# A change to a kernel

A Trainium2 kernel in raw Bass. Each change is traced through the code before it is run; then its result is given, and at the end why.

## The inputs

From the reference program:

~~~python
kernel_name = 'mk_decoder_postln_d1_seqx_r2_d645f7'
~~~

The reference program's inputs, by name, type and shape:

~~~text
x: float32 [32, 100, 512]
ctx_1024: float32 [32, 722, 512]
L0_attn_Wq: float32 [512, 512]
L0_attn_Wk: float32 [512, 512]
L0_attn_Wv: float32 [512, 512]
L0_attn_Wo: float32 [512, 512]
L0_attn_bo: float32 [512]
L0_attn_w: float32 [16]
L0_attn_v: float32 [16]
L0_xattn_Wq: float32 [512, 512]
L0_xattn_bq: float32 [512]
L0_xattn_Wk: float32 [512, 512]
L0_xattn_bk: float32 [512]
L0_xattn_Wv: float32 [512, 512]
L0_xattn_bv: float32 [512]
L0_xattn_Wo: float32 [512, 512]
L0_xattn_bo: float32 [512]
L0_ffn_w_gate: int32 [1536, 512]
L0_ffn_w_up: int32 [1536, 512]
L0_ffn_w_down: int32 [512, 1536]
~~~

## The kernel

This version passes the check below. Parts that the changes do not touch are left out, as marked.

~~~python
from contextlib import ExitStack
import math
import concourse.bass as bass
from concourse import mybir
B, T, S, D, H = 32, 100, 722, 512, 16
HD = D // H
F = 1536
P = 128
KD = D // P
KF = F // P
N = B * T
GT = 640
NG = N // GT
TT = GT // P
HALF = GT // 2
HALF_P = P // 2
QUADS = H // 4
QT = 4 * T
# ... lines 19 to 27 left out
I32 = mybir.dt.int32
# ... lines 29 to 31 left out
def wait(eng, sem, value):
    if isinstance(value, int) and value <= 0:
        return
    eng.wait_ge(sem, value)
def wait_apart(eng, sem, value, passed):
    wait(eng, sem, value)
    eng.sem_inc(passed, 1)
def later(g):
    return not isinstance(g, int) or g > 0
def col(base, width):
    return slice(base, base + width) if isinstance(base, int) else bass.ds(base, width)
def products(pe, out, terms, chunks, lhs, rhs):
    last = None
    for k in range(chunks):
        for n, (a, b) in enumerate(terms):
# ... lines 47 to 50 left out
class Split:
    def __init__(self, sb, name, shape):
        self.parts = [sb(name + "_high", shape, F32R), sb(name + "_low", shape, F32R)]
    def __getitem__(self, part):
        return self.parts[part]
# ... lines 56 to 59 left out
    def load(sp, which=every):
# ... lines 61 to 77 left out
def phase_self_attention(nc, sem, passed, xT, wq, wk, wv, w, v, v_d, o_d, x, bo, bq, x1_d, cq_d, raws, cross_w,
# ... lines 79 to 86 left out
    RING = 3
# ... lines 88 to 90 left out
    MOVES = BLOCKS * (BLOCKS - 1) // 2
    QU = KD * 2
# ... lines 93 to 98 stand in the diff
        def right(held, name, shape, dt=F32):
            return held.enter_context(nc.sbuf_tensor(name, shape, dt, side="right"))
        def unit_sb(name, shape, dt=F32):
            return right(of_units, "A_" + name, shape, dt)
        def out_sb(name, shape, dt=F32):
            return right(of_outputs, "C_" + name, shape, dt)
        def psum(name):
            return ctx.enter_context(nc.psum_tensor("A_" + name, [P, 512], F32))
        staging = [right(ctx, f"wstage{i}", [P, KD, D]) for i in range(2)]
        ident = cross_w("ident", [P, P], F32)
        minus_half = cross_w("minus_half", [P, 1], F32)
        largest = cross_w("biggest1", [P, 1], F32), cross_w("biggest_all", [P, 1], F32), cross_w("inexact", [P, 1], I32)
        W = [Split(unit_sb, n, [P, KD, D]) for n in ("wq", "wk", "wv")]
        wv_raw = unit_sb("wv_raw", [P, KD, D])
        xraw = unit_sb("xraw", [P, KD, GT])
        xs = [Split(unit_sb, f"x{i}", [P, KD, GT]) for i in range(2)]
# ... lines 115 to 121 stand in the diff
        turned = sb("turned", [P, BLOCKS, H, 32])
        pT = [wv_raw[:, :, :].rearrange("p k n -> p (k n)").rearrange("p (a h r) -> p a h r", a=BLOCKS, r=32),
              sb("pT", [P, BLOCKS, H, 32])]
# ... lines 125 to 130 stand in the diff
        ps_t, ps_o = psum("ps_t"), psum("ps_o")
        ps_a = [psum(f"ps_a{i}") for i in range(2)]
        ps_u = [*ps_a, ps_t]
# ... lines 134 to 139 left out
        next_loaded, consts = sem("A_next_loaded"), sem("A_consts")
        arg_done, arg_exp, rhat_step, rhat_done = (sem("A_" + n) for n in ("arg_done", "arg_exp", "rhat_step", "rhat_done"))
# ... lines 142 to 144 left out
        s_done, rel_done, max_done = (sem("A_" + n) for n in ("s_done", "rel_done", "max_done"))
        exp_done, inv_done, norm_done = (sem("A_" + n) for n in ("exp_done", "inv_done", "norm_done"))
# ... lines 147 to 153 stand in the diff
        def block_of(r):
            h = 0 if r < HALVES else 1
            r -= 0 if h == 0 else HALVES + 2
            return r // KD, r % KD, h
        def units_before(s):
            return min(TOTAL, BEFORE + -(-TOTAL * s // B))
# ... lines 160 to 165 stand in the diff
            return b - 2 if b > TWO_FROM else b - 1
        def in_ring(t):
# ... lines 168 to 170 left out
        def beyond(n):
            first = n * HALF // T * T
            return first + T - n * HALF if n % RING == 0 and 0 < first < n * HALF else 0
        def last_unit(b):
            g, r = divmod(b * T + T - 1, GT)
            return UNITS * g + (HALVES - 1 if r < HALF else 2 * HALVES + 1)
        assert units_before(LAST_UNITS) < units_before(LAST_UNITS + 1) == TOTAL
        for s in range(B):
            g, r = divmod(s * T + T - 1, GT)
            assert units_before(s) > last_unit(s)
            assert units_before(s + 1) > UNITS * g + V_UNIT[r // P]
        assert all(beyond(n) <= EXTRA for n in range(2 * NG))
# ... lines 183 to 189 stand in the diff
        rstd = [out_sb(f"rstd{i}", [P, 1]) for i in range(2)]
# ... lines 191 to 197 stand in the diff
        cross = [Split(cross_w, n, [P, KD, D]) for n in ("cross_wk", "cross_wv")]
        ctx_at = nc.sbuf_base
        ctx0 = Split(lambda n, shape, dt: nc.alloc_sbuf_tensor_at(n, shape, dt, offset=ctx_at + (n[-3:] == "low") * 4 * KD * S),
# ... lines 201 to 203 left out
        ps_y, ps_tx = ps_a, [ps_s[:, 0, :], ps_s[:, 1, :]]
        ps_q = [ps_s[:, 2, :], ps_s[:, 3, :], ps_t[:, :], ps_o[:, :]]
# ... lines 206 to 214 stand in the diff
        tx_done, th_done, tl_done = sem("C_t_done"), sem("C_th_done"), sem("C_tl_done")
        q_done, qf_done = sem("C_q_done"), sem("C_qf_done")
# ... lines 217 to 220 left out
        with nc.Block() as block:
            c_load, c_high, c_low = split_weights([r.rearrange("(k p) n -> p k n", p=P) for r in raws], norm_w + cross,
                                                  [t[:, :, :] for t in staging], w_loaded_c, w_high_c, w_low_c, present=2)
            @block.sync
            def _(sp):
                x_cols = xT.rearrange("(k p) t -> p k t", p=P)
                o_tiled = o_d.rearrange("(m p) t -> p m t", p=P)
                def load_x(g):
# ... lines 229 to 231 left out
                    sp.dma_start(xraw[:, :, :], x_cols[:, :, col(g * GT, GT)]).then_inc(x_loaded, 16)
                def store_unit(u):
                    g, r = divmod(u, UNITS)
                    if r in V_UNIT:
                        n = TT * g + V_UNIT.index(r)
                        sp.wait_ge(unit_out, u + 1)
                        sp.dma_start(v_d[col(n * P, P), :], v_out[n % V_RING]).then_inc(v_stored[n % V_RING], 16)
                def load_v(b):
# ... lines 240 to 242 left out
                    sp.dma_start(vs[b % 3][:, :], v_d[col(b * T, T), :]).then_inc(v_loaded[b % 3], 16)
# ... lines 244 to 253 left out
                                         own_turned(b)[32 * a:32 * (a + 1), j, :, :]).then_inc(moved, 16)
                def store_o(b):
# ... lines 256 to 268 stand in the diff
                      .then_inc(x1_stored, 16)
                def store_q(g):
                    for m in range(KD):
                        sp.wait_ge(qf_done, QU * g + 2 * (m + 1))
                        sp.dma_start(cq_d.rearrange("(m p) t -> p m t", p=P)[:, m, col(g * GT, GT)],
                                     qo[:, m, :]).then_inc(q_stored, 16)
                def load_ints(g):
                    for j, w in enumerate((w_gate, w_up, w_down)):
                        wait(sp, biggest_done, 3 * (g - 1) + j + 1)
                        if j < 2:
                            src, dst = w[col(g * P, P), :], ints[j][:, :]
                        else:
                            src = w[col(g * (KF // KD * P), KF // KD * P), :].rearrange("(a p) n -> p a n", p=P)
                            dst = ints[j][:, :].rearrange("p (a n) -> p a n", n=D)
                        sp.dma_start(dst, src).then_inc(int_loaded[j], 16)
                for h in range(2):
                    sp.dma_start(xraw[:, :, h * HALF:(h + 1) * HALF], x_cols[:, :, col(h * HALF, HALF)])\
# ... lines 286 to 292 left out
                for row, dst in ((w, wb), (v, vb)):
# ... lines 294 to 297 left out
                for m in range(4):
                    sp.dma_start(staging[0][HD * m:HD * (m + 1), :, :],
# ... lines 300 to 308 stand in the diff
                        store_unit(stored)
                        stored += 1
# ... lines 311 to 317 left out
                        move(s - 2)
                    if s == LAST_UNITS + 1:
# ... lines 320 to 328 stand in the diff
                        for i in range(2, TT):
                            first_outputs(i)
                    if s == LAST_UNITS + 3:
                        sp.dma_start(bo_b[:, :], bo.rearrange("(a n) -> a n", a=1).broadcast_to([P, D]))\
                          .then_inc(b_loaded, 16)
                        sp.dma_start(bq_c[:, :], bq).then_inc(b_loaded, 16)
                        first_x(0)
                        first_x(1)
                    if s == LAST_UNITS + 4:
# ... lines 338 to 345 left out
                sp.sem_inc(b_freed, 1)
# ... lines 347 to 362 left out
                              .then_inc(ctx0_loaded, 16)
                sp.wait_ge(x1_stored, 16 * NG)
# ... lines 365 to 371 stand in the diff
                                   base=0, pattern=[[-1, P]], channel_multiplier=1).then_inc(consts, 1)
                def split_x(g, k):
# ... lines 374 to 380 left out
                def normalise(b, half):
                    pool.wait_ge(inv_done, 2 * b + half + 1)
                    part = e[b % 2][0:T, HH * half:HH * (half + 1), 0:T]
                    pool.tensor_tensor(part, part, inv[:, half, :].unsqueeze(2).broadcast_to([T, HH, T]), ALU.mult)\
                        .then_inc(norm_done, 1)
                def copy_diagonal(b, splits):
# ... lines 387 to 390 left out
                    for a in range(BLOCKS):
                        rows = slice(32 * a, 32 * (a + 1))
# ... lines 393 to 400 stand in the diff
                    pool.memset(tile[:, :, :], 0.0).then_inc(cleared, 1)
                pool.memset(pT[1][:, :, :, :], 0.0).then_inc(cleared, 1)
                second = slice(HALF, GT)
# ... lines 404 to 412 left out
                pool.affine_select(out=rhat[:, :, :], in_=rhat[:, :, :], compare_op=ALU.is_ge, fill=-MASK,
                                   base=0, pattern=[[0, H], [-1, T]], channel_multiplier=1).then_inc(rhat_done, 1)
# ... lines 415 to 418 left out
                for s in range(1, B + 2):
                    if 2 <= s < TWO_FROM + 2:
                        copy_diagonal(s - 2, splits)
# ... lines 422 to 437 stand in the diff
                        wait(pool, x1_done, n - 1)
                        pool.tensor_tensor(rstd[n % 2][:, :], var_eps[n % 2][:, :], minus_half[:, :], ALU.pow)\
                            .then_inc(rstd_done, 1)
                        if i + 2 < TT:
                            add_bias(g, i + 2)
# ... lines 443 to 448 left out
            def _(act):
# ... lines 450 to 458 left out
                def table_exp(m):
                    if m == 0:
                        act.wait_ge(rows_loaded, 32)
                        act.activation(ev[:, :], vb[:, :], ACT.Exp).then_inc(arg_exp, 1)
                    act.wait_ge(arg_done, 2 + 4 * (m + 1))
                    heads = rhat[:, 4 * m:4 * m + 4, :]
                    act.activation(heads, heads, ACT.Exp).then_inc(arg_exp, 1)
                def take_unit(u):
                    g, r = divmod(u, UNITS)
                    act.wait_ge(unit_done, u + 1)
                    if r in V_UNIT:
                        n = TT * g + V_UNIT.index(r)
# ... lines 471 to 474 left out
                    half = 2 * g + h
                    wait(act, s_done, scored_before(half))
                    first = half % RING * HALF
                    if beyond(half):
                        act.activation(qk[which][:, m, RING * HALF:RING * HALF + beyond(half)],
                                       ps_u[u % 3][:, 0:beyond(half)], ACT.Copy)
                    act.activation(qk[which][:, m, first:first + HALF], ps_u[u % 3][:, 0:HALF], ACT.Copy).then_inc(unit_out, 1)
                def exps(b, half):
                    act.wait_ge(max_done, 2 * b + half + 1)
                    wait(act, inv_done, 2 * (b - 1) + half + 1)
                    for i in range(HH):
                        h = HH * half + i
                        head = e[b % 2][0:T, h, 0:T]
                        act.activation(head, head, ACT.Exp, bias=neg_max[:, b % 2, h:h + 1],
                                       accum_out=rowsum[:, half, i:i + 1]).then_inc(exp_done, 1)
                def take_result(b):
                    act.wait_ge(pv_done, b + 1)
                    wait(act, o_stored[b % 2], 16 * (b // 2))
                    act.activation(oo[b % 2][:, :, :], ps_o[:, :].rearrange("p (m t) -> p m t", m=QUADS)[:, :, 0:T],
# ... lines 494 to 500 stand in the diff
                    n = TT * g + i
                    act.wait_ge(tx_done, n + 1)
# ... lines 503 to 521 left out
                for s in range(B + 3):
                    b, c = s - 3, s - 1
                    for i in range(4):
                        if 0 <= c < B and i < 2:
                            exps(c, i)
                        for u in slot(s, i):
# ... lines 528 to 543 stand in the diff
                for g in range(NG):
                    for i in range(TT):
                        high_x1(g, i)
                    if g + 2 < NG:
                        for i in range(TT):
                            high_o(g + 2, i)
                    if g == 0:
                        act.wait_ge(b_freed, 1)
                        act.wait_ge(pv_done, B)
                        c_high(act, [2, 3])
# ... lines 554 to 558 left out
            def _(dve):
# ... lines 560 to 572 left out
                def table_arguments(m):
                    if m == 0:
# ... lines 575 to 585 stand in the diff
                    dve.wait_ge(arg_exp, m + 2)
                    if m == 0:
                        dve.tensor_scalar(ev[:, :], ev[:, :], 1.0, ISQ, ALU.add, ALU.mult).then_inc(rhat_step, 1)
                    dve.tensor_scalar(heads, heads, 1.0, None, ALU.add).then_inc(arg_done, 1)
                    dve.wait_ge(arg_done, ARGS + m + 1)
                    dve.reciprocal(heads, heads).then_inc(rhat_step, 1)
                    dve.wait_ge(rhat_step, done + 2)
                    for i in range(4):
                        h = 4 * i + m
                        last = dve.tensor_scalar(rhat[:, 4 * m + i, :], rhat[:, 4 * m + i, :], ev[:, h:h + 1], None, ALU.mult)
                    last.then_inc(rhat_step, 1)
                def scale(b):
                    dve.wait_ge(s_done, b + 1)
                    wait(dve, turn_done, 2 * (b - 1))
                    dve.scalar_tensor_tensor(
                        e[b % 2][0:T, :, 0:T].rearrange("p (a m) t -> p a m t", a=4),
                        ps_s[0:T, :, 0:QT].rearrange("p a (m t) -> p a m t", t=T), FLOOR,
                        rhat[:, :, :].rearrange("p (a m) t -> p a m t", a=4), ALU.max, ALU.mult).then_inc(rel_done, 1)
                def maximum(b, half):
                    heads = slice(HH * half, HH * (half + 1))
                    dve.wait_ge(rel_done, b + 1)
                    wait(dve, exp_done, H * (b - 2) + HH * (half + 1))
                    dve.tensor_reduce(neg_max[:, b % 2, heads], e[b % 2][0:T, heads, 0:T], AX.X, ALU.max, negate=True)\
                       .then_inc(max_done, 1)
                def invert_sums(b, half):
                    dve.wait_ge(exp_done, H * b + HH * (half + 1))
                    wait(dve, norm_done, 2 * (b - 1) + half + 1)
                    dve.reciprocal(inv[:, half, :], rowsum[:, half, :]).then_inc(inv_done, 1)
                def turn_blocks(b, half):
                    dve.wait_ge(norm_done, 2 * b + half + 1)
                    wait(dve, moved, 16 * MOVES * (turned_last_by(b) + 1))
                    wait(dve, diag_done, BLOCKS * (turned_last_by(b) + 1))
                    if b == TWO_FROM:
                        dve.wait_ge(unit_done, UNITS * (NG - 1))
                    dve.transpose(own_turned(b)[:, :, HH * half:HH * (half + 1), :].rearrange("p j h r -> p h j r"),
                                  e[b % 2][:, HH * half:HH * (half + 1), :].rearrange("p h (j r) -> p h j r", r=32))\
                       .then_inc(turn_done, 1)
# ... lines 623 to 629 stand in the diff
                    dve.wait_ge(rstd_done, n + 1)
                    if n == 0:
# ... lines 632 to 636 left out
                def norm_tile(g, i):
                    n = TT * g + i
                    s = n % 2
                    dve.wait_ge(y_done, n + 1)
                    dve.wait_ge(xb_done, n + 1)
                    wait(dve, x1_done, n - 1)
                    dve.tensor_tensor(r[s][:, :], ps_y[s][:, :], xb[:, i, :], ALU.add).then_inc(r_done, 1)
                    dve.wait_ge(r_done, n + 1)
                    dve.bn_stats(stats[s][:, :], r[s][:, :]).then_inc(stat_done, 1)
                    wait_apart(dve, stat_done, n + 1, passed)
                    dve.bn_aggr(mv[s][:, :], stats[s][:, :]).then_inc(mv_done, 1)
                    dve.wait_ge(mv_done, n + 1)
                    dve.tensor_scalar(var_eps[s][:, :], mv[s][:, 1:2], EPS, None, ALU.add).then_inc(eps_done, 1)
                    if i:
                        normalise(n - 1)
                    if i == TT - 1:
                        normalise(n)
# ... lines 654 to 672 left out
                def scale_q(g):
                    for u in range(QU):
# ... lines 675 to 680 left out
                        if u in TURN_AFTER and g + 2 < NG:
                            low_o(g + 2, TURN_AFTER[u])
# ... lines 683 to 699 left out
                dve.wait_ge(cleared, 3)
                for s in range(1, B + 2):
# ... lines 702 to 728 stand in the diff
                        if g + 1 < NG:
                            low_x1(g, i)
                            norm_tile(g + 1, i)
                    scale_q(g)
                    if g == 0:
                        c_low(dve, [2, 3])
            @block.tensor
            def _(pe):
                def unit(u):
# ... lines 738 to 746 left out
                    if r in V_UNIT:
                        i = V_UNIT.index(r)
# ... lines 749 to 758 left out
                def scores(b):
                    pe.wait_ge(unit_out, last_unit(b) + 1)
                    wait(pe, rel_done, b)
                    first = in_ring(b * T)
                    for m in range(QUADS):
                        for j in range(4):
                            r = slice(HD * j, HD * (j + 1))
                            last = pe.matmul(ps_s[0:T, j, m * T:(m + 1) * T], qk[0][r, m, first:first + T], qk[1][r, m, first:first + T],
                                             start=True, stop=True, tile_position=(HD * j, 0))
                    last.then_inc(s_done, 1)
                def weighted_sum(b):
                    pe.wait_ge(v_loaded[b % 3], 16 * (b // 3 + 1))
                    wait(pe, o_done, b)
# ... lines 772 to 779 left out
                def project_o(g, i):
                    n = TT * g + i
                    pe.wait_ge(o_low, n + 1)
                    wait(pe, r_done, n - 1)
                    products(pe, ps_y[n % 2][:, :], SPLIT, KD,
                             lambda a, k: os[a][:, k, i * P:(i + 1) * P],
                             lambda b, k: norm_w[0][b][:, k, :]).then_inc(y_done, 1)
                def transpose_x1(g, i):
# ... lines 788 to 790 left out
                    for k in range(KD):
                        last = pe.transpose(ps_tx[n % 2][:, k * P:(k + 1) * P], x1[:, i, k * P:(k + 1) * P],
                                            ident[:, :])
                    last.then_inc(tx_done, 1)
                def project_q(g):
                    pe.wait_ge(tl_done, TT * (g + 1))
                    for u in range(QU):
                        n, m, h = QU * g + u, u // 2, u % 2
                        wait(pe, qf_done, n - 3)
                        products(pe, ps_q[u % 4][:, 0:HALF], SPLIT, KD,
                                 lambda a, k: norm_w[1][a][:, k, m * P:(m + 1) * P],
                                 lambda b, k: turned_x1(g)[b][:, k, h * HALF:(h + 1) * HALF]).then_inc(q_done, 1)
# ... lines 803 to 815 stand in the diff
                pe.wait_ge(consts, 3)
                for s in range(B + 2):
                    for i in range(4):
                        for u in slot(s, i):
                            unit(u)
                        if i == (0 if s > LAST_UNITS else 2) and s < B:
                            scores(s)
                        if s > LAST_UNITS:
# ... lines 824 to 835 stand in the diff
                            transpose_x1(g, i)
                        if g + 1 < NG:
# ... lines 838 to 843 stand in the diff
    ST = -(-S // P)
    LAST = S - (ST - 1) * P
    PARTS = 3
    PART = -(-S // PARTS)
# ... lines 848 to 857 left out
    FULL = S - LAST
    THIRD = 32
# ... lines 860 to 872 left out
    with ExitStack() as ctx:
        W, ident, minus_half, biggest1, biggest_all, inexact, ctx0, q_stored = held
# ... lines 875 to 877 left out
        class Region:
            def __init__(self, start, end):
                self.at, self.end = start, end
            def __call__(self, name, shape, dt=F32):
                held = nc.alloc_sbuf_tensor_at(name, shape, dt, offset=self.at)
                self.at += -(-4 * math.prod(shape[1:]) // 32) * 32
                assert self.at <= self.end
# ... lines 885 to 890 left out
        cs = [ctx0, Split(inputs, "D_ctx1", [P, KD, S])]
# ... lines 892 to 894 left out
        tails = Split(inputs, "D_tails", [P, KD, 3 * P])
# ... lines 896 to 905 left out
        oo = [rest(f"D_o{i}", [P, QUADS, T]) for i in range(2)]
# ... lines 907 to 909 left out
        acts = Split(even, "E_acts", [P, KD, GT])
        acts_raw = Region(even.at - 4 * KD * GT, even.at)("E_acts_raw", [P, KD, GT])
        bo_b = even("E_bo_b", [P, D])
        middle = Region(raw_at, rest_at)
        wos = Split(middle, "E_wo", [P, KD, D])
# ... lines 915 to 926 left out
        first, odd = Region(low, even_at), Region(odd_at, raw_at)
        oraw = first("E_oraw", [P, KD, GT])
        x2 = first("E_x2", [P, TT, D])
        r["b"] = odd("E_r_b", [P, D])
        gated = [odd(f"E_gated{i}", [P, HALF]) for i in range(2)]
        early_at = first.at, odd.at
        hidden = Region(rest_at, nc.sbuf_usable_end)
        hs = Split(hidden, "E_hidden", [P, KF, GT])
        late_at = hidden.at
        def weights(name, dt):
            places = [Region(early_at[0], even_at)] * 2 + [Region(early_at[1], raw_at)] * (EARLY - 2)
            places += [Region(late_at, nc.sbuf_usable_end)] * (PIECES - EARLY)
            return [place(f"E_{name}{n}", [P, F], dt) for n, place in enumerate(places)]
        w_int, w_f32, w_f32r = weights("w_int", I32), weights("w_f32", F32), weights("w_f32r", F32R)
# ... lines 941 to 945 left out
        ps_t = [psum(f"E_ps_t{i}") for i in range(2)]
# ... lines 947 to 950 left out
        b_loaded, consts = sem("D_b_loaded"), sem("D_consts")
        c_loaded = [sem("D_c_loaded0"), sem("D_c_loaded1")]
        c_high, c_low = sem("D_c_high"), sem("D_c_low")
# ... lines 954 to 962 left out
        pv_done, o_done = sem("D_pv_done"), sem("D_o_done")
# ... lines 964 to 998 left out
        turn, unit_count, before = {}, {}, []
# ... lines 1000 to 1007 left out
        def wait_bank(pe, *item):
            if item[0] == "o" and item[1] >= TAIL:
                pe.wait_ge(k_done, KU * B)
                pe.wait_ge(v_done, values_taken(B))
                pe.wait_ge(o_done, item[1])
# ... lines 1013 to 1020 left out
            else:
                pe.wait_ge(o_done, b + 1)
# ... lines 1023 to 1027 left out
        o_loaded = sem("E_o_loaded")
        o_high, o_low = sem("E_o_high"), sem("E_o_low")
# ... lines 1030 to 1061 left out
        with nc.Block() as block:
            @block.sync
            def _(sp):
                c_rows = ctxT.rearrange("b (k p) t -> b p k t", p=P)
                o_rows = o_d.rearrange("(m p) t -> p m t", p=P)
                q_rows = cq_d.rearrange("(m p) t -> p m t", p=P)
                def load_ctx(b, k):
                    wait(sp, c_low, KD * b + k - 1)
                    sp.dma_start(craw[k % 2][:, :], c_rows[b, :, k, :]).then_inc(c_loaded[k % 2], 16)
                def load_tails(q):
# ... lines 1072 to 1075 left out
                    for i in range(3):
                        first, end = FULL + THIRD * i, min(FULL + THIRD * (i + 1), S)
                        sp.dma_start(tails_raw[:, :, (i + 1) * P - THIRD:(i + 1) * P - THIRD + end - first],
                                     c_rows[4 * q + 5, :, :, first:end]).then_inc(t_loaded, 16)
                def load_q(b):
                    wait(sp, q_done, QUADS * b)
                    sp.dma_start(qraw[:, :, :], q_rows[:, :, col(b * T, T)]).then_inc(q_loaded, 16)
                def store(b):
                    sp.wait_ge(o_done, QUADS * (b + 1))
                    sp.dma_start(o_rows[:, :, col(b * T, T)], oo[b % 2][:, :, :]).then_inc(stored[b % 2], 16)
# ... lines 1086 to 1093 left out
                eo_rows = o_d.rearrange("(k p) t -> p k t", p=P)
                def load_o(g):
                    if later(g):
                        sp.wait_ge(o_low, split_before(g))
                    sp.dma_start(oraw[:, :, :], eo_rows[:, :, col(g * GT, GT)]).then_inc(o_loaded, 16)
# ... lines 1099 to 1112 left out
                def load_first_outputs():
                    sp.wait_ge(u_done, max(unit_count[i] for i in unit_count if i[1] == B - 2))
                    sp.wait_ge(c_low, KD * B)
                    sp.dma_start(wo_raw[:, :, :], wo.rearrange("(k p) n -> p k n", p=P)).then_inc(wo_loaded, 16)
                    for par in range(2):
                        sp.wait_ge(stored[par], 16 * (GT * 2 // T // 2 + 1))
                    sp.dma_start(acts_raw[:, :, :], eo_rows[:, :, 0:GT]).then_inc(o_loaded, 16)
# ... lines 1120 to 1122 left out
                sp.dma_start(bk_c[:, :], bk).then_inc(b_loaded, 16)
                sp.dma_start(bv_c[:, :], bv).then_inc(b_loaded, 16)
# ... lines 1125 to 1154 left out
                for i in range(TT):
                    sp.dma_start(first_x1[i][:, :], x1_d[col(i * P, P), :]).then_inc(x1_loaded[i % 2], 16)
# ... lines 1157 to 1188 left out
            def _(pool):
# ... lines 1190 to 1199 left out
                def split_piece(b, k):
# ... lines 1201 to 1203 left out
                    pool.tensor_copy(cs[b % 2][0][:, k, :], craw[k % 2][:, :]).then_inc(c_high, 1)
                    pool.wait_ge(c_high, KD * b + k + 1)
                    pool.tensor_tensor(cs[b % 2][1][:, k, :], craw[k % 2][:, :],
                                       cs[b % 2][0][:, k, :].bitcast(F32), ALU.subtract).then_inc(c_low, 1)
# ... lines 1208 to 1218 left out
                def add_bias(g, i):
                    if later(g):
                        pool.wait_ge(x1_loaded[i % 2], 16 * slot_count(g, i) + 16)
                    else:
                        pool.wait_ge(x1_loaded[i % 2], 16 * slot_count(1, i % 2))
                    rows = x1_rows(g, i)
                    pool.tensor_tensor(rows, rows, bo_b[:, :], ALU.add).then_inc(x1b_done, 1)
# ... lines 1226 to 1246 left out
                def body(g):
                    low_h(g)
                    for i in range(TT):
                        add_bias(g + 1, i)
# ... lines 1251 to 1254 left out
                for i in range(2):
                    pool.memset(fourth[i][:, :], 0.0).then_inc(consts, 1)
                    pool.memset(e[i][:, :, S:ST * P], 0.0).then_inc(consts, 1)
                    pool.memset(vs[i][:, ST - 1, :], 0.0).then_inc(consts, 1)
                pool.memset(qs[:, :, :, :], 0.0).then_inc(consts, 1)
                pool.wait_ge(consts, 8)
# ... lines 1261 to 1263 left out
                for s in range(-PAIRS, MAIN):
# ... lines 1265 to 1272 left out
                    if s >= MAIN - 2:
                        for k in range(2):
                            low_of(acts, acts_raw, o_high, 2 * (s - MAIN + 2) + k, o_low)
                pool.wait_ge(bo_loaded, 16)
                for i in range(3):
                    add_bias(0, i)
# ... lines 1279 to 1281 left out
                add_bias(0, 3)
# ... lines 1283 to 1287 left out
                add_bias(0, 4)
# ... lines 1289 to 1294 left out
            def _(act):
                def take_keys(b, u):
                    m, (first, end) = u // 2, HALVES[u % 2]
                    act.wait_ge(u_done, unit_count["k", b, u])
                    wait(act, s_done, QUADS * (b - 1) + m + 1)
                    act.activation(ks[:, m, first:end], bank("k", b, u)[:, 0:end - first], ACT.Identity,
                                   bias=bk_c[:, m:m + 1]).then_inc(k_done, 1)
                def take_values(b, i):
# ... lines 1303 to 1307 left out
                    if shares(b) and i == ST - 1:
                        q, j = of_four(b)
                        first = THIRD * j
                        size = min(THIRD, LAST - first)
                        act.activation(fourth[q % 2][first:first + size, :],
# ... lines 1313 to 1332 left out
                act.sem_inc(c_high, KD)
                act.wait_ge(q_stored, 64 * NG)
                act.wait_ge(consts, 8)
                act.wait_ge(b_loaded, 32)
# ... lines 1337 to 1353 left out
                def high_o(g):
                    act.wait_ge(o_loaded, 16 * g + 16)
                    if later(g):
                        act.wait_ge(gu_done, HU * g)
                    for i in range(TT):
                        cols = slice(i * P, (i + 1) * P)
                        act.activation(acts[0][:, :, cols], oraw[:, :, cols], ACT.Copy).then_inc(o_high, 1)
# ... lines 1361 to 1430 left out
            def _(dve):
                def maximum(n):
                    dve.wait_ge(s_done, n // 4 + 1)
                    wait(dve, exp_done, n - 3)
                    dve.tensor_reduce(neg_max[:, n % 4:n % 4 + 1], parts_of(n), AX.XY, ALU.max, negate=True)\
                       .then_inc(max_done, 1)
# ... lines 1437 to 1440 left out
                def turn_blocks(s, h):
                    quad = s // 2
                    dve.wait_ge(norm_done[h], s + 1)
                    if quad > 1:
                        dve.wait_ge(moved_sem(quad - 2), moved_count(quad - 2))
                    dve.transpose(turned[quad % 2][:, :, 2 * (s % 2) + h, :].rearrange("p j (t r) -> p t j r", r=32),
                                  e[s % 2][:, h, :].rearrange("p (t j r) -> p t j r", j=BLOCKS, r=32))\
                       .then_inc(turn_done, 1)
                def take_result(quad):
# ... lines 1450 to 1453 left out
                    dve.tensor_scalar(oo[b % 2][:, m, :], bank("o", quad, 0)[:, 0:T], bv_c[:, m:m + 1], None, ALU.add)\
                       .then_inc(o_done, 1)
                dve.sem_inc(c_low, KD)
                dve.tensor_reduce(biggest1[:, :], biggest[:, :], AX.X, ALU.max).then_inc(all_max, 1)
                dve.memset(of_head[:, :, PARTS - 1, PART - 1:PART], FAR).then_inc(consts, 1)
                dve.wait_ge(b_loaded, 32)
                dve.wait_ge(consts, 8)
# ... lines 1461 to 1504 left out
                def low_o(g):
                    for i in range(TT):
                        cols = slice(i * P, (i + 1) * P)
                        dve.wait_ge(o_high, split_before(g) + i + 1)
                        dve.wait_ge(o_loaded, 16 * g + 16)
                        dve.tensor_tensor(acts[1][:, :, cols], oraw[:, :, cols], acts[0][:, :, cols].bitcast(F32),
                                          ALU.subtract).then_inc(o_low, 1)
# ... lines 1512 to 1574 left out
            def _(pe):
                def keys_unit(b, u):
                    m, (first, end) = u // 2, HALVES[u % 2]
                    if u == 0:
                        pe.wait_ge(c_low, KD * (b + 1))
                    wait_bank(pe, "k", b, u)
                    products(pe, bank("k", b, u)[:, 0:end - first], SPLIT, KD,
                             lambda a, k: W[0][a][:, k, m * P:(m + 1) * P],
                             lambda a, k: cs[b % 2][a][:, k, first:end]).then_inc(u_done, 1)
# ... lines 1584 to 1596 left out
                def scores(quad):
                    b, m = quad // QUADS, quad % QUADS
                    if quad == 0:
                        pe.wait_ge(consts, 8)
# ... lines 1601 to 1603 left out
                    def part(j, a):
                        first, end = a * PART, min(a * PART + PART, S)
# ... lines 1606 to 1635 left out
                def project_o(g, i):
                    n = TT * g + i
                    if later(g):
                        pe.wait_ge(o_low, split_before(g) + i + 1)
                    elif i == 0:
                        pe.wait_ge(o_low, KD)
                        pe.wait_ge(wo_low, KD)
                        pe.wait_ge(k_done, KU * B)
                        pe.wait_ge(v_done, values_taken(B))
                        pe.wait_ge(o_done, TAIL)
                    wait(pe, sum_done["a"], n)
                    products(pe, ps_y[:, :], SPLIT, KD, lambda a, k: acts[a][:, k, i * P:(i + 1) * P],
                             lambda a, k: wos[a][:, k, :]).then_inc(y_done, 1)
# ... lines 1649 to 1656 left out
                def feed_forward(w, view):
# ... lines 1658 to 1678 left out
                    def down(g, i, out=ps_d):
                        n = TT * g + i
                        if not later(g) and i == 0:
                            pe.wait_ge(int_done, PIECES)
                            pe.wait_ge(o_done, QUADS * B)
# ... lines 1684 to 1732 left out
def build_decoder(nc, x, xT, ctxT, a_wq, a_wk, a_wv, a_wo, a_bo, a_w, a_v,
                  x_wq, x_bq, x_wk, x_bk, x_wv, x_bv, x_wo, x_bo, w_gate, w_up, w_down, out):
    with ExitStack() as ctx:
        def sem(name):
            return ctx.enter_context(nc.semaphore(name))
# ... lines 1738 to 1741 left out
        o_d, x1_d = dram("self_o", [D, N]), dram("x1", [N, D])
        cq_d, co_d = dram("cross_q", [D, N]), dram("cross_o", [D, N])
        biggest = ctx.enter_context(nc.sbuf_tensor("biggest", [P, 3], F32))
        with ExitStack() as outer:
            def cross_w(name, shape, dt):
                return outer.enter_context(nc.sbuf_tensor(name, shape, dt))
            held = phase_self_attention(nc, sem, passed, xT, a_wq, a_wk, a_wv, a_w, a_v, v_d, o_d, x, a_bo,
# ... lines 1749 to 1781 left out
~~~

## The check

Each version is built for the chip and then run in the instruction-level simulator with its race detector on. The run must end, and the outputs must be finite and agree with the reference within bounds. A version can fail by a data race, a semaphore race, a deadlock, NaN or inf, wrong values, a read of memory that it has not written, or a refusal by the build. The simulator fills memory that was never written with NaN and refuses most reads of bytes that still belong to an earlier tile. The race detector takes semaphore waits and drains, with what follows from them, as order. Queue order serves between TensorE's matmuls and transposes, except in the row-tile case below; on another engine it does not order a compute instruction's write after an earlier compute instruction's read, whatever the distance. It also counts as data races, when nothing orders them, two engines on one PSUM bank and 32-partition quadrant, reads included; two matmuls from different row tiles of one tiling mode into one bank and quadrant; and two Pool instructions in which different Q7 cores both read or both write the same 16 partitions, the cores being counted from each operand's start partition. A wait on an engine's compute instruction covers its earlier compute instructions. Most reads of SBUF or PSUM bytes last written under another tensor's name are refused, padding included.

## Change 1, to the kernel above

~~~diff
--- before.py
+++ after.py
@@ -93,6 +93,8 @@
     TURN_AFTER = {0: 0, 2: 1, 3: 2, 5: 3, 6: 4}
     LAST_UNITS = 28
     TWO_FROM = 25
+    WO_STEP = (25, 26, LAST_UNITS, LAST_UNITS + 1)
+    FIRST_TILES = (range(2), range(2, TT))
     with ExitStack() as ctx, ExitStack() as of_attention, ExitStack() as of_units, ExitStack() as of_outputs:
         def sb(name, shape, dt=F32):
             return of_attention.enter_context(nc.sbuf_tensor("A_" + name, shape, dt))
@@ -115,7 +117,6 @@
         v_out = [staging[1][:, i, :] for i in range(V_RING)]
         of_units.close()
         wb, vb, ev = (sb(n, [T, H]) for n in ("wb", "vb", "ev"))
-        dist_i, dist = sb("dist_i", [T, T], I32), sb("dist", [T, T])
         rhat = sb("rhat", [T, H, T])
         vs = [sb(f"v{i}", [T, D]) for i in range(3)]
         e = [sb(f"e{i}", [P, H, P]) for i in range(2)]
@@ -125,6 +126,7 @@
         neg_max = sb("neg_max", [T, 2, H])
         rowsum, inv = sb("rowsum", [T, 2, HH]), sb("inv", [T, 2, HH])
         oo = [sb(f"o{i}", [P, QUADS, T]) for i in range(2)]
+        dist_i, dist = oo[0][0:T, 0, :].bitcast(I32), oo[1][0:T, 0, :]
         qk = [sb(n, [P, KD, RING * HALF + EXTRA]) for n in "qk"]
         late_turned = nc.alloc_sbuf_tensor_at("A_late_turned", [P, BLOCKS, H, 32], F32, offset=nc.sbuf_base)
         ps_s = ctx.enter_context(nc.psum_tensor("A_ps_s", [P, 4, 512], F32))
@@ -147,7 +149,7 @@
         turn_done, pv_done, o_done = (sem("A_" + n) for n in ("turn_done", "pv_done", "o_done"))
         moved, diag_done, cleared = sem("A_moved"), sem("A_diag_done"), sem("A_cleared")
         o_stored = [sem("A_o_stored0"), sem("A_o_stored1")]
-        a_freed, b_freed = sem("A_freed"), sem("B_freed")
+        xwq_loaded, b_freed = sem("A_xwq_loaded"), sem("B_freed")
         ARGS = 2 + H
         def turned_x1(g):
             return os if g == NG - 1 else x1s
@@ -160,6 +162,8 @@
         def slot(s, i):
             first, last = units_before(s), units_before(s + 1)
             return range(min(first + i, last), min(first + i + 1, last) if i < 3 else last)
+        def landed(g, i):
+            return 16 * (g + (2 if i < 2 else TT - 2))
         def own_turned(b):
             return late_turned if b >= TWO_FROM and b % 2 else turned
         def turned_last_by(b):
@@ -183,7 +187,6 @@
         bo_b, bq_c = out_sb("bo_b", [P, D]), out_sb("bq_c", [P, KD])
         oraw, os = out_sb("oraw", [P, KD, GT]), Split(out_sb, "o", [P, KD, GT])
         xb = out_sb("xb", [P, TT, D])
-        r = [out_sb(f"r{i}", [P, D]) for i in range(2)]
         stats = [out_sb(f"stats{i}", [P, 6]) for i in range(2)]
         mv = [out_sb(f"mv{i}", [P, 2]) for i in range(2)]
         var_eps = [out_sb(f"var_eps{i}", [P, 1]) for i in range(2)]
@@ -191,7 +194,10 @@
         x1 = out_sb("x1", [P, TT, D])
         qo = out_sb("qo", [P, KD, GT])
         piece_max = out_sb("piece_max", [P, 3])
-        norm_w = [Split(lambda n, shape, dt: right(of_outputs, n, shape, dt), n, [P, KD, D]) for n in ("self_wo", "cross_wq")]
+        late_wq = Split(lambda n, shape, dt: right(of_outputs, n, shape, dt), "cross_wq", [P, KD, D])
+        r = [out_sb(f"r{i}", [P, D]) for i in range(2)]
+        early_wo = Split(lambda n, shape, dt: right(of_outputs, n, shape, dt), "self_wo", [P, KD, D])
+        norm_w = [early_wo, late_wq]
         of_attention.close()
         x1s = Split(out_sb, "x1s", [P, KD, GT])
         ints = [out_sb(f"ints{j}", [P, F], I32) for j in range(3)]
@@ -206,9 +212,9 @@
         b_loaded = sem("C_b_loaded")
         w_loaded_c = [sem("C_w_loaded0"), sem("C_w_loaded1")]
         w_high_c, w_low_c = sem("C_w_high"), sem("C_w_low")
-        o_loaded = sem("C_o_loaded")
+        o_loaded = [sem("C_o_loaded0"), sem("C_o_loaded1")]
         o_high, o_low = sem("C_o_high"), sem("C_o_low")
-        xb_loaded, xb_done = sem("C_x_loaded"), sem("C_xb_done")
+        xb_loaded, xb_done = [sem("C_x_loaded0"), sem("C_x_loaded1")], sem("C_xb_done")
         y_done, r_done, stat_done, mv_done, eps_done = (sem("C_" + n) for n in
                                                         ("y_done", "r_done", "stat_done", "mv_done", "eps_done"))
         rstd_done, x1_done, x1_stored = sem("C_rstd_done"), sem("C_x1_done"), sem("C_x1_stored")
@@ -256,13 +262,19 @@
                     sp.wait_ge(o_done, b + 1)
                     sp.dma_start(o_tiled[:, :, col(b * T, T)], oo[b % 2][:, :, :]).then_inc(o_stored[b % 2], 16)
                 def load_o(g):
-                    wait(sp, o_low, TT * g)
-                    sp.dma_start(oraw[:, :, :], o_d.rearrange("(k p) t -> p k t", p=P)[:, :, col(g * GT, GT)])\
-                      .then_inc(o_loaded, 16)
+                    for h, tiles in enumerate(FIRST_TILES):
+                        sp.wait_ge(o_low, TT * (g - 1) + tiles.stop)
+                        first, end = tiles.start * P, tiles.stop * P
+                        sp.dma_start(oraw[:, :, first:end],
+                                     o_d.rearrange("(k p) t -> p k t", p=P)[:, :, g * GT + first:g * GT + end])\
+                          .then_inc(o_loaded[h], 16)
                 def load_x1(g):
-                    wait(sp, r_done, TT * g)
-                    sp.dma_start(xb[:, :, :], x[col(g * GT, GT), :].rearrange("(i p) n -> p i n", p=P))\
-                      .then_inc(xb_loaded, 16)
+                    for h, tiles in enumerate(FIRST_TILES):
+                        sp.wait_ge(r_done, TT * (g - 1) + tiles.stop)
+                        first, end = tiles.start * P, tiles.stop * P
+                        sp.dma_start(xb[:, tiles.start:tiles.stop, :],
+                                     x[g * GT + first:g * GT + end, :].rearrange("(i p) n -> p i n", p=P))\
+                          .then_inc(xb_loaded[h], 16)
                 def store(g):
                     sp.wait_ge(x1_done, TT * (g + 1))
                     sp.dma_start(x1_d[col(g * GT, GT), :].rearrange("(i p) n -> p i n", p=P), x1[:, :, :])\
@@ -300,9 +312,9 @@
                                  next_w[0][col(m * P, P), :].rearrange("(j d) n -> d j n", j=4)).then_inc(next_loaded, 16)
                 def first_outputs(i):
                     sp.dma_start(oraw[:, :, i * P:(i + 1) * P],
-                                 o_d.rearrange("(k p) t -> p k t", p=P)[:, :, i * P:(i + 1) * P]).then_inc(o_loaded, 16)
+                                 o_d.rearrange("(k p) t -> p k t", p=P)[:, :, i * P:(i + 1) * P]).then_inc(o_loaded[i // 2 > 0], 16)
                 def first_x(i):
-                    sp.dma_start(xb[:, i, :], x[i * P:(i + 1) * P, :]).then_inc(xb_loaded, 16)
+                    sp.dma_start(xb[:, i, :], x[i * P:(i + 1) * P, :]).then_inc(xb_loaded[i // 2 > 0], 16)
                 stored = 0
                 for s in range(B + 3):
                     while stored < units_before(s):
@@ -320,9 +332,8 @@
                         sp.wait_ge(unit_done, TOTAL)
                         for i in range(V_RING):
                             sp.wait_ge(v_stored[i], 16 * ((TT * NG - i + V_RING - 1) // V_RING))
-                        sp.sem_inc(a_freed, 1)
                         sp.dma_start(staging[1][:, :, :], next_w[1].rearrange("(k p) n -> p k n", p=P))\
-                          .then_inc(next_loaded, 16)
+                          .then_inc(xwq_loaded, 16)
                         first_outputs(0)
                         first_outputs(1)
                     if s == LAST_UNITS + 2:
@@ -365,7 +376,7 @@
                 store_q(NG - 1)
             @block.gpsimd
             def _(pool):
-                pool.iota(dist_i[:, :], [[-1, T]], base=0, channel_multiplier=1).then_inc(consts, 1)
+                pool.iota(dist_i, [[-1, T]], base=0, channel_multiplier=1).then_inc(consts, 1)
                 pool.memset(ident[:, :], 0.0).then_inc(consts, 1)
                 pool.wait_ge(consts, 2)
                 pool.affine_select(out=ident[:, :], in_=ident[:, :], compare_op=ALU.not_equal, fill=1.0,
@@ -393,8 +404,7 @@
                         pool.tensor_copy(pT[b % 2][rows, a, :, :], own_turned(b)[rows, a, :, :]).then_inc(diag_done, 1)
                     pool.wait_ge(diag_done, BLOCKS * (b + 1))
                 def add_bias(g, i):
-                    if i == 0:
-                        pool.wait_ge(xb_loaded, 16 * (g + TT))
+                    pool.wait_ge(xb_loaded[i // 2 > 0], landed(g, i))
                     pool.tensor_tensor(xb[:, i, :], xb[:, i, :], bo_b[:, :], ALU.add).then_inc(xb_done, 1)
                 pool.memset(minus_half[:, :], -0.5).then_inc(consts, 1)
                 for tile in e:
@@ -422,16 +432,22 @@
                     if s <= B:
                         normalise(s - 1, 0)
                         normalise(s - 1, 1)
+                    if s == B + 1:
+                        pool.wait_ge(xb_done, 2)
                     if s >= TWO_FROM + 2:
                         copy_diagonal(s - 2, splits)
+                    if s == B:
+                        pool.wait_ge(b_loaded, 32)
+                        add_bias(0, 0)
+                        add_bias(0, 1)
                     for g in range(2, NG):
                         if 0 <= s - (6 * g - 8) < KD:
                             split_x(g, s - (6 * g - 8))
                             splits += 1
-                pool.wait_ge(b_loaded, 32)
                 for g in range(NG):
-                    add_bias(g, 0)
-                    add_bias(g, 1)
+                    if g > 0:
+                        add_bias(g, 0)
+                        add_bias(g, 1)
                     for i in range(TT):
                         n = TT * g + i
                         pool.wait_ge(eps_done, n + 1)
@@ -494,7 +510,7 @@
                                    ACT.Copy).then_inc(o_done, 1)
                 def high_o(g, i):
                     cols = slice(i * P, (i + 1) * P)
-                    act.wait_ge(o_loaded, 16 * (g + TT))
+                    act.wait_ge(o_loaded[i // 2 > 0], landed(g, i))
                     wait(act, y_done, TT * (g - 1) + i + 1)
                     act.activation(os[0][:, :, cols], oraw[:, :, cols], ACT.Copy).then_inc(o_high, 1)
                 def high_x1(g, i):
@@ -528,16 +544,17 @@
                             take_unit(u)
                         if b >= 0 and i == 2:
                             take_result(b)
+                    if s in WO_STEP:
+                        act.wait_ge(next_loaded, 64)
+                        c_high(act, [0], [WO_STEP.index(s)])
                     if s == B - 2:
-                        act.wait_ge(a_freed, 1)
-                        act.wait_ge(next_loaded, 80)
-                        c_high(act, [0], range(2))
+                        high_o(0, 0)
+                        high_o(0, 1)
                     if s == B - 1:
-                        c_high(act, [0], range(2, KD))
-                    if s == B:
-                        for i in range(TT):
+                        for i in range(2, TT):
                             high_o(0, i)
                     if s == B + 1:
+                        act.wait_ge(xwq_loaded, 16)
                         c_high(act, [1])
                 for i in range(TT):
                     high_o(1, i)
@@ -575,11 +592,11 @@
                         dve.wait_ge(rows_loaded, 32)
                         dve.wait_ge(consts, 1)
                         dve.tensor_scalar(wb[:, :], wb[:, :], -1.0, None, ALU.mult).then_inc(arg_done, 1)
-                        dve.tensor_scalar(dist[:, :], dist_i[:, :], 0.0, None, ALU.max).then_inc(arg_done, 1)
+                        dve.tensor_scalar(dist, dist_i, 0.0, None, ALU.max).then_inc(arg_done, 1)
                         dve.wait_ge(arg_done, 2)
                     for i in range(4):
                         h = 4 * i + m
-                        dve.tensor_scalar(rhat[:, 4 * m + i, :], dist[:, :], wb[:, h:h + 1], vb[:, h:h + 1],
+                        dve.tensor_scalar(rhat[:, 4 * m + i, :], dist, wb[:, h:h + 1], vb[:, h:h + 1],
                                           ALU.mult, ALU.add).then_inc(arg_done, 1)
                 def table_rest(m):
                     heads, done = rhat[:, 4 * m:4 * m + 4, :], 2 * m
@@ -623,7 +640,7 @@
                 def low_o(g, i):
                     cols = slice(i * P, (i + 1) * P)
                     dve.wait_ge(o_high, TT * g + i + 1)
-                    dve.wait_ge(o_loaded, 16 * (g + TT))
+                    dve.wait_ge(o_loaded[i // 2 > 0], landed(g, i))
                     dve.tensor_tensor(os[1][:, :, cols], oraw[:, :, cols], os[0][:, :, cols].bitcast(F32),
                                       ALU.subtract).then_inc(o_low, 1)
                 def normalise(n):
@@ -702,27 +719,39 @@
                     b, c = s - 2, s - 1
                     if c < B:
                         scale(c)
-                    if s == B + 1:
-                        dve.wait_ge(a_freed, 1)
-                        dve.wait_ge(next_loaded, 80)
-                        c_low(dve, [0], range(2))
+                        maximum(c, 0)
                     if b >= 0:
                         invert_sums(b, 1)
                     if s == B + 1:
-                        c_low(dve, [0], range(2, KD))
-                    for half in range(2):
-                        if c < B:
-                            maximum(c, half)
-                        if b >= 0:
-                            turn_blocks(b, half)
+                        for i in range(2, TT):
+                            low_o(0, i)
+                    if b >= 0:
+                        turn_blocks(b, 0)
+                    if c < B:
+                        maximum(c, 1)
+                    if b >= 0:
+                        turn_blocks(b, 1)
+                    if s - 1 in WO_STEP:
+                        dve.wait_ge(next_loaded, 64)
+                        c_low(dve, [0], [WO_STEP.index(s - 1)])
+                    if s == B:
+                        low_o(0, 0)
+                        low_o(0, 1)
                     if c < B:
                         invert_sums(c, 0)
-                for i in range(TT):
-                    low_o(0, i)
-                c_low(dve, [1])
-                for i in range(TT):
-                    norm_tile(0, i)
-                    low_o(1, i)
+                norm_tile(0, 0)
+                norm_tile(0, 1)
+                low_o(1, 0)
+                norm_tile(0, 2)
+                low_o(1, 1)
+                dve.wait_ge(xwq_loaded, 16)
+                c_low(dve, [1], range(2))
+                norm_tile(0, 3)
+                low_o(1, 2)
+                c_low(dve, [1], range(2, KD))
+                norm_tile(0, 4)
+                low_o(1, 3)
+                low_o(1, 4)
                 dve.wait_ge(b_loaded, 32)
                 for g in range(NG):
                     for i in range(TT):
@@ -803,13 +832,13 @@
                         if u in TURN_AFTER and g + 2 == NG:
                             transpose_x1(NG - 1, TURN_AFTER[u])
                 def between(s, i):
-                    if s == B + 1 and i > 1:
-                        if i == 2:
+                    if s >= B and i > 1:
+                        if s == B and i == 2:
                             pe.wait_ge(w_low_c, KD)
-                        project_o(0, i - 2)
+                        project_o(0, 2 * (s - B) + i - 2)
                     elif i < 3:
                         wait(pe, unit_out, TOTAL)
-                        pe.matmul(ps_a[i % 2][0:T, 0:QT], ident[0:T, 0:T], rhat[:, 0:4, :].rearrange("p m t -> p (m t)"),
+                        pe.matmul(ps_t[0:T, 0:QT], ident[0:T, 0:T], rhat[:, 0:4, :].rearrange("p m t -> p (m t)"),
                                   start=True, stop=True)
                 for u in range(units_before(0)):
                     unit(u)
@@ -824,12 +853,9 @@
                             between(s, i)
                         if i == 1 and s >= 3:
                             weighted_sum(s - 3)
-                project_o(0, 2)
+                project_o(0, 4)
                 weighted_sum(B - 1)
-                for i in range(3, TT):
-                    project_o(0, i)
                 pe.wait_ge(rel_done, B)
-                pe.wait_ge(o_done, B)
                 for g in range(NG):
                     for i in range(TT):
                         if g + 1 < NG:
@@ -838,6 +864,7 @@
                             project_o(g + 1, i)
                     if g == 0:
                         pe.wait_ge(w_low_c, 2 * KD)
+                        pe.wait_ge(o_done, B)
                     project_q(g)
     return cross, ident, minus_half, *largest, ctx0, q_stored
 def phase_cross_and_feed_forward(nc, sem, passed, ctxT, cq_d, held, bk, bv, o_d, x1_d, wo, bo, w_gate, w_up, w_down, biggest, out):
~~~

### Trace

1. The diff, hunk by hunk.
 - Adds `WO_STEP = (25, 26, 28, 29)` and `FIRST_TILES`.
 - `dist_i` and `dist` become views of `oo[0]` and `oo[1]`.
 - `a_freed` goes and `xwq_loaded` comes. `landed(g, i)` is new.
 - `r` and the `norm_w` splits are reordered on the right-hand side.
 - `o_loaded` and `xb_loaded` become pairs. `load_o` and `load_x1` are split into tiles 0-1 and 2-4.
 - `first_outputs` and `first_x` pick a semaphore by tile.
 - Pool: `iota` writes the view, `add_bias` waits per half, and `add_bias(0, 0..1)` moves to s = B with an `xb_done` wait at s = B + 1.
 - Act: `c_high` goes one chunk at a time by `WO_STEP`, and `high_o(0, ·)` moves to s = 30 and 31.
 - DVE: the loop is reordered, `low_o(0, ·)` moves to s = 32 and 33, and the tail interleaves `norm_tile(0, ·)` with `low_o(1, ·)`.
 - PE: `between` projects tiles 0-3 at s = 32 and 33 and warms up in `ps_t`. After the loop come `project_o(0, 4)` and then `weighted_sum(B - 1)`. The `o_done` wait moves to just before the first `project_q`.

2. Can `oo` destroy `dist`? The first `oo` write is `take_result(0)`, behind `act.wait_ge(pv_done, b + 1)`. That sum needs normalised scores, which need `scale(0)`, which DVE issues after reading `dist` for the table. The view is [100, 100] in a [128, 4, 100] tensor, under one name, written by `iota` and by the DVE maximum before the reads. The order holds.

3. Does `early_wo` overwrite x data still in use at s = 25? Depth in bytes below staging: units are W to 49152, `wv_raw` to 57344, `xraw` to 67584, `xs[0]` high to 77824 and low to 88064, `xs[1]` to 108544. Outputs reach 63808 before the weights, `late_wq` ends at 80192, `r` at 84288, `early_wo` high at 92480 and low at 100672.
 - The high part meets `xs[0]` low only at depths 84288-88064. Addresses grow as depth falls, so these are its offsets 4416-8192, chunks 2 and 3.
 - Chunks 0 and 1 (s = 25, 26) fall on `xs[1]`, last used by group 3. With 21 units a group, that is unit 83, and `units_before(26)` is past 84, so Act has already waited for it.
 - Chunk 2 is written at s = 28, after Act took unit 105 in the same step. The assertion on `LAST_UNITS` fixes that. No overlap in time.

4. Does the low part meet `late_turned`? The left side sums to about 82912 bytes, so `late_turned` ends near 91104. With about 208 KiB usable, `early_wo` ends near 212800 - 16384 - 100672, about 95700. They stay apart by these printed sizes.

5. Do the split counts agree? `landed(0, 0)` = 32 is met by two DMAs and `landed(0, 2)` = 48 by three. Group 1 adds 16 to each: 48 and 64, as `landed` gives. `load_o(1)` waits `o_low` 2 and 5, after both readers of each half passed. The thresholds match.

6. Does the Pool move bring core conflicts? `copy_diagonal` ends in a `diag_done` wait, and `xb_done` 2 precedes the next copy. Both sides are held.

7. Do the early projections run? At s = 32, `project_o(0, 0)` needs `w_low_c` 4 (DVE finishes at s = 30) and `o_low` 1 (DVE, s = 32, after `high_o(0, 0)` at Act's s = 30). Tile 1 needs `r_done` 0. At s = 33, tile 2 needs `r_done` 1 and tile 3 needs `r_done` 2, and these come from `norm_tile(0, 0)` and `norm_tile(0, 1)`. Reaching `r_done` 2 needs only `y_done` 2 and `xb_done` 2 from step 32 once DVE leaves its loop. DVE's `turn_blocks(31, ·)` needs Pool's `normalise(31)`, not PE's last sum. These proceed.

8. Next on PE is `project_o(0, 4)`: n = 4, so `wait(pe, r_done, n - 1)` asks for `r_done` 3. The third increment is the add in `norm_tile(0, 2)`. Is anything between that add and PE's position waiting on PE? The DVE tail reads `norm_tile(0, 0)`, `norm_tile(0, 1)`, `low_o(1, 0)`, `norm_tile(0, 2)`.

9. `low_o(1, 0)` begins with `dve.wait_ge(o_high, TT * g + i + 1)`, which is `o_high` 6. Group 0 supplies five: two at s = 30 and three at s = 31. The sixth is Act's `high_o(1, 0)`, printed after the Act loop in `for i in range(TT): high_o(1, i)`.

10. The Act loop is `for s in range(B + 3)`. At s = 34, b = 31, and i = 2 calls `take_result(31)`, whose first line is `act.wait_ge(pv_done, b + 1)`, so 32. `high_o(1, 0)` stands behind it, and the Trainium skill states ScalarE's queue is strict FIFO.

11. `pv_done` 32 needs `weighted_sum(31)`. The PE loop is `range(B + 2)` with `weighted_sum(s - 3)`, so its last is 30 at s = 33. Number 31 follows `project_o(0, 4)` in the code. The Trainium skill says matmuls start and complete in program order, so it cannot pass the blocked projection.

12. The circle closes. PE waits for `r_done` 3 with DVE at 2. DVE waits for `o_high` 6 with Act at 5. Act waits for `pv_done` 32 with PE at 31. The old order asked only `r_done` 1 before `weighted_sum(B - 1)`, supplied by `norm_tile(0, 0)` ahead of `low_o(1, 0)`, so it had no such circle.

13. The remaining place is `pe.wait_ge(o_done, B)`, moved. `ps_o` is first reused by `project_q`, behind the moved wait. The body of `if n == 0` in `normalise` is left out.

14. Weighing: storage reuse and counts close. The three-engine circle is fixed by program order and holds on every schedule, with no earlier fault found. The forecast is that the run stalls near the end of the attention loop, with PE at `project_o(0, 4)`.

Verdict before the run: it deadlocks (chance of passing: 3 in 100).

### Result

The version deadlocked.

~~~text
DeadlockException: Deadlock detected!
simulate(): machine quiescent with 29 timeline(s) still parked — deadlock:
  core 0 I-1214: parked on SemWait { wait: SyncWait { sync_type: semaphore, id: 166, ant_name: Some("C_eps_done"), wait_mode: sem_ge_imm, wait_value: Some(3), wait_reg: None }, receive_overhead_ns: 8 }
  core 0 I-2439: parked on SemWait { wait: SyncWait { sync_type: semaphore, id: 138, ant_name: Some("A_pv_done"), wait_mode: sem_ge_imm, wait_value: Some(32), wait_reg: None }, receive_overhead_ns: 4 }
  core 0 I-3479: parked on SemWait { wait: SyncWait { sync_type: semaphore, id: 157, ant_name: Some("C_o_high"), wait_mode: sem_ge_imm, wait_value: Some(6), wait_reg: None }, receive_overhead_ns: 11 }
  core 0 I-592: parked on SemWait { wait: SyncWait { sync_type: semaphore, id: 139, ant_name: Some("A_o_done"), wait_mode: sem_ge_imm, wait_value: Some(32), wait_reg: None }, receive_overhead_ns: 0 }
  core 0 I-6925: parked on SemWait { wait: SyncWait { sync_type: semaphore, id: 163, ant_name: Some("C_r_done"), wait_mode: sem_ge_imm, wait_value: Some(3), wait_reg: None }, receive_overhead_ns: 29 }
[cut]
~~~

## Trying a fix

Steps 8 to 12 found it: the parked waits on `C_r_done` 3, `C_o_high` 6 and `A_pv_done` 32 are its circle; `C_eps_done` 3 and `A_o_done` 32 hang on it. `weighted_sum(B - 1)` must precede `project_o(0, 4)`, leaving the early projections and DVE's order alone. The message is cut.

~~~diff
--- before.py
+++ after.py
@@ -854,6 +854,6 @@
                         if i == 1 and s >= 3:
                             weighted_sum(s - 3)
+                weighted_sum(B - 1)
                 project_o(0, 4)
-                weighted_sum(B - 1)
                 pe.wait_ge(rel_done, B)
                 for g in range(NG):
~~~

PE now needs only `r_done` 2 before sum 31. Then `pv_done` 32 frees Act, `high_o(1, 0)` frees `low_o(1, 0)`, and `norm_tile(0, 2)` gives `r_done` 3 for the last projection. No count or space changes. The risk is a race that the stall hid; x1 lies over `wv_raw`, which `pT[0]` uses until sum 30, and the left-out body of `if n == 0` likely guards it. The later waits look satisfiable. Chance of passing: 80 in 100.

The patched version passed the check.

The run confirms that with sum 31 issued ahead of `project_o(0, 4)` the program ends, without a race and with right values; the patched version was not run on a chip. It is a cure: what PE issues ahead of the last sum now needs only `r_done` 2. It gives up having tile 4's projection in front of the last sum. The forecast's guard in `if n == 0` was a guess at left-out lines; the pass does not show what stands there.

## Why change 1 failed

The rule that decides is program order in the code: an engine blocked on a wait issues nothing that stands behind it, even when that later work is what the other engines need. The Trainium skill gives ScalarE and VectorE strict FIFO queues and PE matmuls in program order. Before the change, PE asked only for `r_done` 1 ahead of the last sum, and `norm_tile(0, 0)` stood ahead of `low_o(1, 0)`. A chip would hang too (not run).

The trace in hindsight. The forecast before the first run was right, and steps 8 to 12 decided it.

Step 3 is false in "after Act took unit 105": by its own 21 units a group, with group 3 ending at unit 83, the last unit is 104, and 105 is the count. Its conclusion is unaffected.

Step 3's 21 units and step 4's "about 82912 bytes" rest on left-out lines. The patched version shares that placement and the split semaphores, so its pass settles the doubts of steps 3 to 6 for the checker.

To carry over. When a change reorders work on any engine, take each engine's next blocking wait around the moved work, the hand-over between loops included, and find whose program order holds the increment that meets it. Follow it across all engines until a supplier is free or the circle closes.
